# A change to a kernel

A Trainium2 kernel in Tile for eight cores. Each change is traced through the code before it is run; then its result is given, and at the end why.

## The inputs

From the reference program:

~~~python
kernel_name = 'mk_adj_resnorm_d4_adj_256_d4dc5c'
~~~

The reference program's inputs, by name, type and shape, before any split over the cores:

~~~text
x: bfloat16 [4096, 256]
adj: bfloat16 [4096, 4096]
L0_gnn_Wqkv: bfloat16 [256, 768]
L0_gnn_bqkv: bfloat16 [768]
L0_gnn_Wout: bfloat16 [256, 256]
L0_gnn_bout: bfloat16 [256]
L0_gnn_graph_bias: bfloat16 [1, 1, 1]
L1_gnn_W: bfloat16 [256, 256]
L1_gnn_a: bfloat16 [512]
L2_gnn_W: bfloat16 [256, 256]
L2_gnn_b: bfloat16 [256]
L3_gnn_W: bfloat16 [256, 256]
~~~

## The kernel

This version passes the check below.

~~~python
from concourse import bass, mybir, masks
BF = mybir.dt.bfloat16
F32 = mybir.dt.float32
I32 = mybir.dt.int32
ALU = mybir.AluOpType
ACTF = mybir.ActivationFunctionType
AX = mybir.AxisListType
EPS = 1e-5
D_LO, D_HI = 1e-25, 1e30
AB_HI = 30.0
T = 4
R = 8
KV = 516
GROUP = [list(range(R))]
def input_shard_spec():
    return {"adj": (("core_a", "core_b", "hbm"), None)}
def kernel(tc, ins, outs):
    nc = tc.nc
    pid = nc.sync.partition_id()
    pidv = nc.vector.partition_id()
    out = outs[0]
    with tc.sbuf_pool(name="keep", bufs=1) as keep, tc.sbuf_pool(name="work", bufs=2) as work:
        nc.scalar.preload_act_table_set("natural_log_exp_and_others")
        xo = keep.tile([128, T, 256], BF, name="xo")
        nc.sync.dma_start(out=xo[:], in_=ins["x"][bass.ds(pid * 512, 512), :].rearrange("(t p) d -> p t d", p=128))
        wqkv = keep.tile([128, 2, 768], BF, name="wqkv")
        nc.scalar.dma_start(out=wqkv[:], in_=ins["L0_gnn_Wqkv"].rearrange("(k p) n -> p k n", p=128))
        bqk = keep.tile([128, 4], BF, name="bqk")
        bvr = keep.tile([1, 256], BF, name="bvr")
        gb = keep.tile([128, 1], BF, name="gb")
        with nc.allow_non_contiguous_dma(reason="small vectors"):
            nc.scalar.dma_start(out=bqk[:], in_=ins["L0_gnn_bqkv"][0:512].rearrange("(c p) -> p c", p=128))
            nc.scalar.dma_start(out=bvr[:], in_=ins["L0_gnn_bqkv"][512:768].rearrange("(o n) -> o n", o=1))
            nc.scalar.dma_start(out=gb[:], in_=ins["L0_gnn_graph_bias"].rearrange("a b c -> a (b c)").to_broadcast([128, 1]))
        ident = keep.tile([128, 128], BF, name="ident")
        masks.make_identity(nc, ident[:])
        qblk = keep.tile([128, 2, T, 2, 128], BF, name="qblk")
        nc.gpsimd.memset(qblk[:], 0.0)
        a12 = keep.tile([128, 2, 2], BF, name="a12")
        a12s = keep.tile([128, 4], BF, name="a12s")
        bias0 = keep.tile([128, 256], BF, name="bias0")
        bias2 = keep.tile([128, 256], BF, name="bias2")
        wout = keep.tile([128, 2, 256], BF, name="wout")
        w1 = keep.tile([128, 2, 260], BF, name="w1")
        w2n = keep.tile([128, 2, 256], BF, name="w2n")
        w3 = keep.tile([128, 2, 256], BF, name="w3")
        eps = keep.tile([128, 1], F32, name="eps")
        nc.vector.memset(eps[:], EPS)
        onesc = keep.tile([128, 1], BF, name="onesc")
        nc.vector.memset(onesc[:], 1.0)
        onesr = keep.tile([1, 128], BF, name="onesr")
        nc.vector.memset(onesr[:], 1.0)
        bqkf = keep.tile([128, 4], F32, name="bqkf")
        gbf = keep.tile([128, 1], F32, name="gbf")
        adjT = [keep.tile([128, R, 512], BF, name=f"adjT{t}") for t in range(T)]
        kvs = [keep.tile([128, KV], BF, name=f"kvs{t}") for t in range(T)]
        kva = [keep.tile([128, R, KV], BF, name=f"kva{t}") for t in range(T)]
        s1 = [keep.tile([128, 259], BF, name=f"s1_{t}") for t in range(T)]
        e1 = [keep.tile([128, R, 260], BF, name=f"e1_{t}") for t in range(T)]
        s2 = [keep.tile([128, 258], BF, name=f"s2_{t}") for t in range(T)]
        s3 = [keep.tile([128, 256], BF, name=f"s3_{t}") for t in range(T)]
        s4 = [keep.tile([128, 256], BF, name=f"s4_{t}") for t in range(T)]
        cb = keep.tile([128, 512], F32, name="cb")
        eb = keep.tile([128, 512], BF, name="eb")
        xb = keep.tile([128, T, 256], F32, name="xb")
        xn = keep.tile([128, T, 256], BF, name="xn")
        x2p = keep.tile([128, T, 256], F32, name="x2p")
        deg = keep.tile([128, T], F32, name="deg")
        dinv = keep.tile([128, T], F32, name="dinv")
        dinv2 = keep.tile([128, T], F32, name="dinv2")
        av = keep.tile([128, T], F32, name="av")
        w2T = keep.tile([128, 2, 256], BF, name="w2T")
        wa1r = keep.tile([128, 2, 2, 128], BF, name="wa1r")
        bad = keep.tile([128, T], F32, name="bad")
        flag = keep.tile([1, 1], I32, name="flag")
        shared = [a[:] for g in (kva, e1) for a in g]
        adjq = ins["adj"].rearrange("(q p) c -> q p c", p=128)
        outv = out[:, :].rearrange("(r t p) f -> t p r f", r=R, p=128)
        def gather(dst, src, cc, k):
            dst = dst[:, :, 0:src.shape[-1]]
            inc = cc.remote_dma_broadcast_einops(dst, src[:], remote_sem=cc.sems[k], repeat="R p f -> S p R f")
            cc.wait_inc(cc.sems[k], inc, acquire=[dst])
        def rsqrt(o, i, bias):
            nc.scalar.activation(o, i, ACTF.Ln, bias=bias)
            nc.scalar.activation(o, o, ACTF.Exp, scale=-0.5)
        def layernorm(src_ap, dst):
            st = work.tile([128, 6], F32, name="st")
            nc.vector.bn_stats(out=st[:], in_=src_ap)
            mv = work.tile([128, 2], F32, name="mv")
            nc.vector.bn_aggr(out=mv[:], in_=st[:])
            rs = work.tile([128, 1], F32, name="rs")
            rsqrt(rs[:], mv[:, 1:2], eps[:])
            nc.vector.tensor_scalar(out=dst, in0=src_ap, scalar1=mv[:, 0:1], scalar2=rs[:], op0=ALU.subtract, op1=ALU.mult)
        def transposed(psum, src_bf, tag="ep"):
            tp = psum.tile([128, 2, 128], BF, name="xtp", tag=tag, bufs=1)
            for k in range(2):
                nc.tensor.transpose(tp[:, k, :], src_bf[:, k * 128:(k + 1) * 128], ident[:])
            xt = work.tile([128, 2, 128], BF, name="xt")
            nc.scalar.copy(xt[:], tp[:])
            return xt
        def accumulators(ps):
            a = [ps.tile([128, 2, 512], F32, name="accs", tag="S") for i in range(2)]
            return [a[q // 2][:, q % 2, :] for q in range(T)]
        def l0_head(acc, t, slow):
            a4 = acc[:, 0:260].rearrange("p (h c) -> p h c", h=4)
            den = work.tile([128, 4], F32, name="den")
            nc.vector.tensor_copy(den[:], a4[:, :, 64])
            rc = work.tile([128, 4], F32, name="rc")
            nc.vector.reciprocal(rc[:], den[:])
            o = work.tile([128, 4, 64], BF, name="o")
            nc.vector.tensor_tensor(out=o[:], in0=a4[:, :, 0:64], in1=rc[:].unsqueeze(2).to_broadcast([128, 4, 64]), op=ALU.mult)
            if not slow:
                nc.vector.tensor_copy(deg[:, t:t + 1], acc[:, 260:261])
            return den, o
        def l0_epilogue(ps, den, o, t, slow, cc):
            ot = transposed(ps, o[:].rearrange("p h c -> p (h c)"))
            py = ps.tile([128, 256], F32, name="py", tag="ep", bufs=1)
            for k in range(2):
                nc.tensor.matmul(py[:], lhsT=ot[:, k, :], rhs=wout[:, k, :], start=(k == 0), stop=(k == 1))
            y = work.tile([128, 256], F32, name="y")
            nc.vector.tensor_tensor(out=y[:], in0=py[:], in1=xb[:, t, :], op=ALU.add)
            layernorm(y[:], xn[:, t, :])
            x1T = transposed(ps, xn[:, t, :])
            pw = ps.tile([128, 258], F32, name="pw", tag="ep", bufs=1)
            for k in range(2):
                nc.tensor.matmul(pw[:], lhsT=x1T[:, k, :], rhs=w1[:, k, 0:258], start=(k == 0), stop=False, skip_group_check=True)
            for k in range(2):
                nc.tensor.matmul(pw[:, 256:258], lhsT=x1T[:, k, :], rhs=w1[:, k, 258:260], start=False, stop=(k == 1), skip_group_check=True)
            if slow:
                nc.vector.tensor_copy(av[:, t:t + 1], pw[:, 256:257])
                nc.vector.tensor_copy(s1[t][:, 0:256], pw[:, 0:256])
                nc.vector.memset(s1[t][:, 256:257], 1.0)
            else:
                B = work.tile([128, 1], F32, name="B")
                nc.scalar.activation(B[:], pw[:, 257:258], ACTF.Exp)
                nc.vector.tensor_scalar(out=s1[t][:, 0:256], in0=pw[:, 0:256], scalar1=B[:], scalar2=None, op0=ALU.mult)
                nc.scalar.copy(s1[t][:, 256:257], B[:])
            nc.vector.tensor_copy(s1[t][:, 257:258], pw[:, 257:258])
            nc.vector.tensor_tensor(out=s1[t][:, 258:259], in0=pw[:, 257:258], in1=s1[t][:, 257:258], op=ALU.subtract)
            gather(e1[t], s1[t], cc, 4 + t)
            if not slow:
                pb = ps.tile([128, 128], F32, name="pb", tag="ep", bufs=1)
                ok = work.tile([128, 6], F32, name="ok")
                nc.vector.tensor_copy(ok[:, 4:6], pw[:, 256:258])
                nc.vector.tensor_tensor(out=ok[:, 4:6], in0=ok[:, 4:6], in1=ok[:, 4:6], op=ALU.mult)
                nc.vector.tensor_scalar(out=ok[:, 4:6], in0=ok[:, 4:6], scalar1=AB_HI * AB_HI, scalar2=None, op0=ALU.is_lt)
                nc.vector.tensor_scalar(out=ok[:, 0:4], in0=den[:], scalar1=D_LO, scalar2=None, op0=ALU.is_gt)
                nc.vector.scalar_tensor_tensor(out=ok[:, 0:4], in0=den[:], scalar=D_HI, in1=ok[:, 0:4], op0=ALU.is_lt, op1=ALU.mult)
                mn = work.tile([128, 1], F32, name="mn")
                nc.vector.tensor_reduce(out=mn[:], in_=ok[:], op=ALU.min, axis=AX.X)
                nc.vector.tensor_scalar(out=bad[:, t:t + 1], in0=mn[:], scalar1=-1.0, scalar2=1.0, op0=ALU.mult, op1=ALU.add)
                for k in range(2):
                    for x in range(2):
                        nc.tensor.matmul(pb[:], lhsT=wa1r[:, k, x, :], rhs=x1T[:, k, :], start=(k == 0 and x == 0), stop=(k == 1 and x == 1))
                c = slice(t * 128, (t + 1) * 128)
                nc.scalar.activation(eb[:, c], pb[:], ACTF.Exp, scale=-0.8)
                nc.vector.tensor_scalar(out=cb[:, c], in0=pb[:], scalar1=-0.8, scalar2=None, op0=ALU.mult)
        def l1_epilogue(ps, acc, t, cc):
            rc = work.tile([128, 1], F32, name="rc1")
            nc.vector.reciprocal(rc[:], acc[:, 256:257])
            y = work.tile([128, 256], F32, name="y")
            nc.vector.scalar_tensor_tensor(out=y[:], in0=acc[:, 0:256], scalar=rc[:], in1=xn[:, t, :], op0=ALU.mult, op1=ALU.add)
            layernorm(y[:], xn[:, t, :])
            x2T = transposed(ps, xn[:, t, :], ("ep", "tp")[t % 2])
            pz = ps.tile([128, 256], F32, name="pz", tag="acc")
            for k in range(2):
                nc.tensor.matmul(pz[:], lhsT=x2T[:, k, :], rhs=w2T[:, k, :], start=(k == 0), stop=(k == 1))
            nc.vector.tensor_scalar(out=s2[t][:, 0:256], in0=pz[:], scalar1=dinv2[:, t:t + 1], scalar2=None, op0=ALU.mult)
            nc.gpsimd.tensor_copy(s2[t][:, 256:258], bad[:, t:t + 1].to_broadcast([128, 2]))
            gather(kva[t], s2[t], cc, 8 + t)
            nc.gpsimd.tensor_tensor(out=x2p[:, t, :], in0=xn[:, t, :], in1=bias2[:], op=ALU.add)
        def l2_epilogue(ps, acc, t, cc):
            y = work.tile([128, 256], F32, name="y")
            nc.vector.scalar_tensor_tensor(out=y[:], in0=acc[:, 0:256], scalar=dinv2[:, t:t + 1], in1=x2p[:, t, :], op0=ALU.mult, op1=ALU.add)
            layernorm(y[:], xn[:, t, :])
            x3T = transposed(ps, xn[:, t, :], ("ep", "tp")[t % 2])
            pz = ps.tile([128, 256], F32, name="pz", tag="acc")
            for k in range(2):
                nc.tensor.matmul(pz[:], lhsT=x3T[:, k, :], rhs=w3[:, k, :], start=(k == 0), stop=(k == 1))
            nc.vector.tensor_scalar(out=s3[t][:], in0=pz[:], scalar1=dinv[:, t:t + 1], scalar2=None, op0=ALU.mult)
            gather(e1[t], s3[t], cc, 12 + t)
        def l3_epilogue(ps, acc, t, cc):
            hr = work.tile([128, 256], F32, name="hr")
            nc.scalar.activation(hr[:], acc[:, 0:256], ACTF.Relu, scale=dinv[:, t:t + 1])
            y = work.tile([128, 256], F32, name="y")
            nc.vector.tensor_tensor(out=y[:], in0=hr[:], in1=xn[:, t, :], op=ALU.add)
            layernorm(y[:], s4[t][:])
            gather(kva[t], s4[t], cc, 16 + t)
            nc.sync.dma_start(out=outv[t], in_=kva[t][:, :, 0:256])
        def propagate(ps, src, epilogue, cc):
            acc = accumulators(ps)
            def mm(t, q):
                for r in range(R):
                    nc.tensor.matmul(acc[q][:, 0:256], lhsT=adjT[t][:, r, q * 128:(q + 1) * 128], rhs=src[t][:, r, 0:256], start=(t == 0 and r == 0), stop=(t == T - 1 and r == R - 1))
            for t in range(2):
                for q in range(T):
                    mm(t, q)
            for q in range(T):
                for t in range(2, T):
                    mm(t, q)
                epilogue(ps, acc[q], q, cc)
        def tail_layers(ps, cc):
            propagate(ps, kva, l2_epilogue, cc)
            propagate(ps, e1, l3_epilogue, cc)
        with tc.psum_pool(name="ps", bufs=2) as ps, tc.collective(replica_groups=GROUP, shared_outs=shared, sems=20) as cc:
            with tc.sbuf_pool(name="m0p", bufs=1) as m0p:
                m0 = [m0p.tile([128, R, 512], BF, name=f"m0_{t}") for t in range(T)]
                with tc.sbuf_pool(name="l0", bufs=1) as l0:
                    anat = [l0.tile([128, R, T, 128], BF, name="anat", tag="anat", bufs=2) for q in range(T)]
                    def load_adj(eng, q):
                        eng.dma_start(out=anat[q][:].rearrange("p r t c -> p (r t c)"), in_=adjq[q])
                    load_adj(nc.sync, 0)
                    xoT = l0.tile([128, 2, 512], BF, name="xoT")
                    for k in range(2):
                        tp = ps.tile([128, 512], BF, name="tp0", tag="acc")
                        for t in range(T):
                            nc.tensor.transpose(tp[:, t * 128:(t + 1) * 128], xo[:, t, k * 128:(k + 1) * 128], ident[:])
                        nc.vector.tensor_copy(xoT[:, k, :], tp[:])
                    nc.vector.tensor_copy(bqkf[:], bqk[:])
                    pks = []
                    for pr in range(2):
                        pk = ps.tile([128, 512], F32, name="pk", tag="S")
                        for k in range(2):
                            nc.tensor.matmul(pk[:], lhsT=wqkv[:, k, 256 + pr * 128:256 + (pr + 1) * 128], rhs=xoT[:, k, :], start=(k == 0), stop=(k == 1))
                        pks.append(pk)
                    for t in range(T):
                        for pr in range(2):
                            nc.vector.tensor_scalar(out=kvs[t][:, pr * 128:(pr + 1) * 128], in0=pks[pr][:, t * 128:(t + 1) * 128], scalar1=bqkf[:, 2 + pr:3 + pr], scalar2=None, op0=ALU.add)
                        pv = ps.tile([128, 256], F32, name="pv", tag="acc")
                        for k in range(2):
                            nc.tensor.matmul(pv[:], lhsT=xoT[:, k, t * 128:(t + 1) * 128], rhs=wqkv[:, k, 512:768], start=(k == 0), stop=False)
                        nc.tensor.matmul(pv[:], lhsT=onesr[:], rhs=bvr[:], start=False, stop=True)
                        v4 = kvs[t][:, 256:516].rearrange("p (h c) -> p h c", h=4)
                        nc.scalar.copy(v4[:, :, 0:64], pv[:].rearrange("p (h c) -> p h c", h=4))
                        nc.vector.memset(v4[:, :, 64:65], 1.0)
                        gather(kva[t], kvs[t], cc, t)
                    load_adj(nc.gpsimd, 1)
                    nc.vector.tensor_copy(gbf[:], gb[:])
                    for pr in range(2):
                        pq = ps.tile([128, T, 128], F32, name="pq", tag="S")
                        for k in range(2):
                            nc.tensor.matmul(pq[:], lhsT=wqkv[:, k, pr * 128:(pr + 1) * 128], rhs=xoT[:, k, :], start=(k == 0), stop=(k == 1))
                        for hh in range(2):
                            pp = slice(hh * 64, hh * 64 + 64)
                            nc.vector.tensor_scalar(out=qblk[pp, pr, :, hh, :], in0=pq[pp, :, :], scalar1=bqkf[pp, pr:pr + 1], scalar2=None, op0=ALU.add)
                    with nc.allow_non_contiguous_dma(reason="small vectors"):
                        nc.gpsimd.dma_start(out=a12s[:], in_=ins["L1_gnn_a"].rearrange("(c p) -> p c", p=128))
                        nc.gpsimd.dma_start(out=bias0[:], in_=ins["L0_gnn_bout"].rearrange("(o n) -> o n", o=1).to_broadcast([128, 256]))
                        nc.gpsimd.dma_start(out=bias2[:], in_=ins["L2_gnn_b"].rearrange("(o n) -> o n", o=1).to_broadcast([128, 256]))
                    nc.gpsimd.dma_start(out=wout[:], in_=ins["L0_gnn_Wout"].rearrange("(k p) n -> p k n", p=128))
                    nc.gpsimd.dma_start(out=w1[:, :, 0:256], in_=ins["L1_gnn_W"].rearrange("(k p) n -> p k n", p=128))
                    nc.gpsimd.dma_start(out=w2n[:], in_=ins["L2_gnn_W"].rearrange("(k p) n -> p k n", p=128))
                    nc.gpsimd.dma_start(out=w3[:], in_=ins["L3_gnn_W"].rearrange("(k p) n -> p k n", p=128))
                    load_adj(nc.sync, 2)
                    load_adj(nc.sync, 3)
                    def build(q, t):
                        qc = slice(q * 128, (q + 1) * 128)
                        tp = ps.tile([128, R, 128], BF, name="tpa", tag="tp", bufs=1)
                        for r in range(R):
                            nc.tensor.transpose(tp[:, r, :], anat[q][:, r, t, :], ident[:])
                        aT = adjT[t][:, :, qc]
                        nc.vector.tensor_copy(aT, tp[:])
                        ee = l0.tile([128, R, 128], BF, name="ee", bufs=2)
                        nc.scalar.activation(ee[:], tp[:], ACTF.Exp, scale=gbf[:])
                        nz = l0.tile([128, R, 128], BF, name="nz", bufs=2)
                        nc.vector.tensor_scalar(out=nz[:], in0=aT, scalar1=0.0, scalar2=None, op0=ALU.not_equal)
                        mm = l0.tile([128, R, 128], BF, name="mm", bufs=3)
                        nc.vector.tensor_tensor(out=mm[:], in0=ee[:], in1=nz[:], op=ALU.mult)
                        return mm
                    def attend(q, t, acc, mm):
                        qc = slice(q * 128, (q + 1) * 128)
                        for r in range(0, R, 2):
                            S = ps.tile([128, 2, 4, 128], F32, name="S", tag="S")
                            for i in range(2):
                                for pr in range(2):
                                    nc.tensor.matmul(S[:, i, 2 * pr:2 * pr + 2, :], lhsT=kva[t][:, r + i, pr * 128:(pr + 1) * 128], rhs=qblk[:, pr, q, :, :], start=True, stop=True, skip_group_check=True)
                            pe = l0.tile([128, 2, 4, 128], BF, name="pe", bufs=3)
                            nc.scalar.activation(pe[:], S[:], ACTF.Exp, scale=0.125)
                            pm = l0.tile([128, 2, 4, 128], BF, name="pm", bufs=3)
                            nc.vector.tensor_tensor(out=pm[:], in0=pe[:], in1=mm[:, r:r + 2, :].unsqueeze(2).to_broadcast([128, 2, 4, 128]), op=ALU.mult)
                            for i in range(2):
                                first, last = (t == 0 and r + i == 0), (t == T - 1 and r + i == R - 1)
                                for hd in range(4):
                                    nc.tensor.matmul(acc[:, hd * 65:(hd + 1) * 65], lhsT=pm[:, i, hd, :], rhs=kva[t][:, r + i, 256 + hd * 65:256 + (hd + 1) * 65], start=(first and hd == 0), stop=last, skip_group_check=True)
                                nc.tensor.matmul(acc[:, 260:261], lhsT=adjT[t][:, r + i, qc], rhs=onesc[:], start=False, stop=last, skip_group_check=True)
                        nc.vector.tensor_scalar(out=m0[t][:, :, qc], in0=adjT[t][:, :, qc], scalar1=0.0, scalar2=None, op0=ALU.is_gt)
                        if t == q:
                            own = m0[t][:, bass.ds(pidv, 1), qc]
                            nc.vector.tensor_tensor(out=own, in0=own, in1=ident[:].unsqueeze(1), op=ALU.max)
                    def later_weights():
                        for t in range(T):
                            nc.gpsimd.tensor_tensor(out=xb[:, t, :], in0=xo[:, t, :], in1=bias0[:], op=ALU.add)
                        nc.vector.tensor_copy(a12[:], a12s[:].rearrange("p (s k) -> p k s", s=2))
                        w1T = l0.tile([128, 2, 256], BF, name="w1T")
                        for (src, dst) in ((w1, w1T), (w2n, w2T)):
                            tp = ps.tile([128, 2, 256], BF, name="tpw", tag="ep", bufs=1)
                            for a in range(2):
                                for b in range(2):
                                    nc.tensor.transpose(tp[:, b, a * 128:(a + 1) * 128], src[:, a, b * 128:(b + 1) * 128], ident[:])
                            nc.vector.tensor_copy(dst[:], tp[:])
                        for k in range(2):
                            pa = ps.tile([128, 2], F32, name="pa", tag="ep", bufs=1)
                            for c in range(2):
                                nc.tensor.matmul(pa[:], lhsT=w1T[:, c, k * 128:(k + 1) * 128], rhs=a12[:, c, :], start=(c == 0), stop=(c == 1))
                            nc.vector.tensor_copy(w1[:, k, 256:258], pa[:])
                            nc.vector.tensor_tensor(out=w1[:, k, 258:260], in0=pa[:], in1=w1[:, k, 256:258], op=ALU.subtract)
                            for x in range(2):
                                nc.vector.tensor_copy(wa1r[:, k, x, :], w1[:, k, 256 + 2 * x:257 + 2 * x].to_broadcast([128, 128]))
                    steps = [(q, t) for q in range(T) for t in range(T)]
                    mms = {steps[0]: build(*steps[0])}
                    pending = None
                    for n, (q, t) in enumerate(steps):
                        if t == 0:
                            acc = ps.tile([128, 261], F32, name="acc", tag="acc")
                        if n + 1 < len(steps):
                            mms[steps[n + 1]] = build(*steps[n + 1])
                        attend(q, t, acc, mms.pop((q, t)))
                        if (q, t) == (0, 2):
                            later_weights()
                        if t == 1 and pending:
                            l0_epilogue(ps, *pending, q - 1, False, cc)
                        if t == T - 1:
                            pending = l0_head(acc, q, False)
                    l0_epilogue(ps, *pending, T - 1, False, cc)
                rsqrt(dinv[:], deg[:], 0.0)
                zz = work.tile([128, T], F32, name="zz")
                nc.vector.tensor_scalar(out=zz[:], in0=deg[:], scalar1=0.0, scalar2=None, op0=ALU.is_equal)
                dd = work.tile([128, T], F32, name="dd")
                nc.vector.tensor_tensor(out=dd[:], in0=deg[:], in1=zz[:], op=ALU.add)
                rsqrt(dd[:], dd[:], 0.0)
                nc.vector.tensor_scalar(out=zz[:], in0=zz[:], scalar1=-1.0, scalar2=1.0, op0=ALU.mult, op1=ALU.add)
                nc.vector.tensor_tensor(out=dinv2[:], in0=dd[:], in1=zz[:], op=ALU.mult)
                with tc.sbuf_pool(name="l1", bufs=1, reuse_waits="tile") as l1:
                    acc = accumulators(ps)
                    fac = []
                    for t in range(T):
                        bb = l1.tile([128, R], F32, name="bb", tag=f"bb{t}")
                        nc.vector.tensor_tensor(out=bb[:], in0=e1[t][:, :, 257], in1=e1[t][:, :, 258], op=ALU.add)
                        Ff = l1.tile([128, R], F32, name="Ff", tag=f"Ff{t}")
                        nc.scalar.activation(Ff[:], bb[:], ACTF.Exp, scale=-0.8)
                        lf = l1.tile([128, R], F32, name="lf", tag=f"lf{t}")
                        nc.vector.tensor_scalar(out=lf[:], in0=bb[:], scalar1=-0.8, scalar2=None, op0=ALU.mult)
                        fac.append((Ff, lf))
                    def weights(t, r, q0, q1, name, bufs):
                        Ff, lf = fac[t]
                        c, n = slice(q0 * 128, q1 * 128), (q1 - q0) * 128
                        pf = l1.tile([128, 2, n], BF, name="pf", tag="pf", bufs=4)
                        for i in range(2):
                            if (r + i) % 3 == 1:
                                rl = l1.tile([128, n], F32, name="rl", tag="rl", bufs=2)
                                nc.scalar.activation(rl[:], cb[:, c], ACTF.Relu, bias=lf[:, r + i:r + i + 1])
                                nc.scalar.activation(pf[:, i, :], rl[:], ACTF.Exp)
                            else:
                                nc.vector.tensor_scalar(out=pf[:, i, :], in0=eb[:, c], scalar1=Ff[:, r + i:r + i + 1], scalar2=1.0, op0=ALU.mult, op1=ALU.max)
                        pm = l1.tile([128, 2, n], BF, name=name, tag=name, bufs=bufs)
                        nc.vector.tensor_tensor(out=pm[:], in0=pf[:], in1=m0[t][:, r:r + 2, c], op=ALU.mult)
                        return pm
                    def mm1(q, pm, q0, t, r, start=False, stop=False):
                        nc.tensor.matmul(acc[q][:, 0:257], lhsT=pm[:, r % 2, (q - q0) * 128:(q - q0 + 1) * 128], rhs=e1[t][:, r, 0:257], start=start, stop=stop)
                    for (t, q0, q1) in ((0, 0, 3), (0, 3, 4), (1, 0, 4)):
                        for r2 in range(0, R, 2):
                            pm = weights(t, r2, q0, q1, "pm1", 3)
                            for r in (r2, r2 + 1):
                                for q in range(q0, q1):
                                    mm1(q, pm, q0, t, r, start=(t == 0 and r == 0))
                    for h in range(2):
                        pms = {(t, r): weights(t, r, 2 * h, 2 * h + 2, "pm2", 9) for t in range(2, T) for r in range(0, R, 2)}
                        for q in range(2 * h, 2 * h + 2):
                            for t in range(2, T):
                                for r in range(R):
                                    mm1(q, pms[t, r - r % 2], 2 * h, t, r, stop=(t == T - 1 and r == R - 1))
                            l1_epilogue(ps, acc[q], q, cc)
            tail_layers(ps, cc)
~~~

## The check

Each version is built for the chip and then run in the instruction-level simulator with its race detector on. The run must end, and the outputs must be finite and agree with the reference within bounds. A version can fail by a data race, a semaphore race, a deadlock, NaN or inf, wrong values, a read of memory that it has not written, or a refusal by the build. The simulator fills memory that was never written with NaN and refuses most reads of bytes that still belong to an earlier tile. Tile gives a tile its slot at its first write; tiles of one tag take their slots in the order in which the code first writes them, while other ready work may be reordered; a deadlock over slots is found when the kernel is built.

## Change 1, to the kernel above

~~~diff
--- before.py
+++ after.py
@@ -20,22 +20,18 @@
     pidv = nc.vector.partition_id()
     out = outs[0]
     with tc.sbuf_pool(name="keep", bufs=1) as keep, tc.sbuf_pool(name="work", bufs=2) as work:
+        ET = mybir.EngineType
+        early = tc.manual_schedule(engines={ET.PE, ET.Activation, ET.DVE, ET.Pool, ET.SP})
+        early.__enter__()
         nc.scalar.preload_act_table_set("natural_log_exp_and_others")
         xo = keep.tile([128, T, 256], BF, name="xo")
         nc.sync.dma_start(out=xo[:], in_=ins["x"][bass.ds(pid * 512, 512), :].rearrange("(t p) d -> p t d", p=128))
         wqkv = keep.tile([128, 2, 768], BF, name="wqkv")
-        nc.scalar.dma_start(out=wqkv[:], in_=ins["L0_gnn_Wqkv"].rearrange("(k p) n -> p k n", p=128))
         bqk = keep.tile([128, 4], BF, name="bqk")
         bvr = keep.tile([1, 256], BF, name="bvr")
         gb = keep.tile([128, 1], BF, name="gb")
-        with nc.allow_non_contiguous_dma(reason="small vectors"):
-            nc.scalar.dma_start(out=bqk[:], in_=ins["L0_gnn_bqkv"][0:512].rearrange("(c p) -> p c", p=128))
-            nc.scalar.dma_start(out=bvr[:], in_=ins["L0_gnn_bqkv"][512:768].rearrange("(o n) -> o n", o=1))
-            nc.scalar.dma_start(out=gb[:], in_=ins["L0_gnn_graph_bias"].rearrange("a b c -> a (b c)").to_broadcast([128, 1]))
         ident = keep.tile([128, 128], BF, name="ident")
-        masks.make_identity(nc, ident[:])
         qblk = keep.tile([128, 2, T, 2, 128], BF, name="qblk")
-        nc.gpsimd.memset(qblk[:], 0.0)
         a12 = keep.tile([128, 2, 2], BF, name="a12")
         a12s = keep.tile([128, 4], BF, name="a12s")
         bias0 = keep.tile([128, 256], BF, name="bias0")
@@ -114,13 +110,17 @@
             return den, o
         def l0_epilogue(ps, den, o, t, slow, cc):
             ot = transposed(ps, o[:].rearrange("p h c -> p (h c)"))
+            yield
             py = ps.tile([128, 256], F32, name="py", tag="ep", bufs=1)
             for k in range(2):
                 nc.tensor.matmul(py[:], lhsT=ot[:, k, :], rhs=wout[:, k, :], start=(k == 0), stop=(k == 1))
             y = work.tile([128, 256], F32, name="y")
             nc.vector.tensor_tensor(out=y[:], in0=py[:], in1=xb[:, t, :], op=ALU.add)
+            yield
             layernorm(y[:], xn[:, t, :])
+            yield
             x1T = transposed(ps, xn[:, t, :])
+            yield
             pw = ps.tile([128, 258], F32, name="pw", tag="ep", bufs=1)
             for k in range(2):
                 nc.tensor.matmul(pw[:], lhsT=x1T[:, k, :], rhs=w1[:, k, 0:258], start=(k == 0), stop=False, skip_group_check=True)
@@ -133,15 +133,23 @@
             else:
                 B = work.tile([128, 1], F32, name="B")
                 nc.scalar.activation(B[:], pw[:, 257:258], ACTF.Exp)
+                nc.scalar.copy(s1[t][:, 256:257], B[:])
                 nc.vector.tensor_scalar(out=s1[t][:, 0:256], in0=pw[:, 0:256], scalar1=B[:], scalar2=None, op0=ALU.mult)
-                nc.scalar.copy(s1[t][:, 256:257], B[:])
             nc.vector.tensor_copy(s1[t][:, 257:258], pw[:, 257:258])
             nc.vector.tensor_tensor(out=s1[t][:, 258:259], in0=pw[:, 257:258], in1=s1[t][:, 257:258], op=ALU.subtract)
             gather(e1[t], s1[t], cc, 4 + t)
             if not slow:
-                pb = ps.tile([128, 128], F32, name="pb", tag="ep", bufs=1)
                 ok = work.tile([128, 6], F32, name="ok")
                 nc.vector.tensor_copy(ok[:, 4:6], pw[:, 256:258])
+                yield
+                pb = ps.tile([128, 128], F32, name="pb", tag="ep", bufs=1)
+                for k in range(2):
+                    for x in range(2):
+                        nc.tensor.matmul(pb[:], lhsT=wa1r[:, k, x, :], rhs=x1T[:, k, :], start=(k == 0 and x == 0), stop=(k == 1 and x == 1))
+                c = slice(t * 128, (t + 1) * 128)
+                nc.scalar.activation(eb[:, c], pb[:], ACTF.Exp, scale=-0.8)
+                nc.vector.tensor_scalar(out=cb[:, c], in0=pb[:], scalar1=-0.8, scalar2=None, op0=ALU.mult)
+                yield
                 nc.vector.tensor_tensor(out=ok[:, 4:6], in0=ok[:, 4:6], in1=ok[:, 4:6], op=ALU.mult)
                 nc.vector.tensor_scalar(out=ok[:, 4:6], in0=ok[:, 4:6], scalar1=AB_HI * AB_HI, scalar2=None, op0=ALU.is_lt)
                 nc.vector.tensor_scalar(out=ok[:, 0:4], in0=den[:], scalar1=D_LO, scalar2=None, op0=ALU.is_gt)
@@ -149,12 +157,7 @@
                 mn = work.tile([128, 1], F32, name="mn")
                 nc.vector.tensor_reduce(out=mn[:], in_=ok[:], op=ALU.min, axis=AX.X)
                 nc.vector.tensor_scalar(out=bad[:, t:t + 1], in0=mn[:], scalar1=-1.0, scalar2=1.0, op0=ALU.mult, op1=ALU.add)
-                for k in range(2):
-                    for x in range(2):
-                        nc.tensor.matmul(pb[:], lhsT=wa1r[:, k, x, :], rhs=x1T[:, k, :], start=(k == 0 and x == 0), stop=(k == 1 and x == 1))
-                c = slice(t * 128, (t + 1) * 128)
-                nc.scalar.activation(eb[:, c], pb[:], ACTF.Exp, scale=-0.8)
-                nc.vector.tensor_scalar(out=cb[:, c], in0=pb[:], scalar1=-0.8, scalar2=None, op0=ALU.mult)
+            yield
         def l1_epilogue(ps, acc, t, cc):
             rc = work.tile([128, 1], F32, name="rc1")
             nc.vector.reciprocal(rc[:], acc[:, 256:257])
@@ -209,40 +212,111 @@
                     anat = [l0.tile([128, R, T, 128], BF, name="anat", tag="anat", bufs=2) for q in range(T)]
                     def load_adj(eng, q):
                         eng.dma_start(out=anat[q][:].rearrange("p r t c -> p (r t c)"), in_=adjq[q])
+                    nc.scalar.dma_start(out=wqkv[:], in_=ins["L0_gnn_Wqkv"].rearrange("(k p) n -> p k n", p=128))
+                    with nc.allow_non_contiguous_dma(reason="small vectors"):
+                        nc.scalar.dma_start(out=bqk[:], in_=ins["L0_gnn_bqkv"][0:512].rearrange("(c p) -> p c", p=128))
+                        nc.scalar.dma_start(out=bvr[:], in_=ins["L0_gnn_bqkv"][512:768].rearrange("(o n) -> o n", o=1))
+                        nc.scalar.dma_start(out=gb[:], in_=ins["L0_gnn_graph_bias"].rearrange("a b c -> a (b c)").to_broadcast([128, 1]))
                     load_adj(nc.sync, 0)
+                    masks.make_identity(nc, ident[:])
+                    nc.gpsimd.memset(qblk[:], 0.0)
+                    for t in range(T):
+                        nc.vector.memset(kvs[t][:, 256:516].rearrange("p (h c) -> p h c", h=4)[:, :, 64:65], 1.0)
                     xoT = l0.tile([128, 2, 512], BF, name="xoT")
                     for k in range(2):
-                        tp = ps.tile([128, 512], BF, name="tp0", tag="acc")
+                        tp = ps.tile([128, 512], BF, name="tp0", tag="tp")
                         for t in range(T):
                             nc.tensor.transpose(tp[:, t * 128:(t + 1) * 128], xo[:, t, k * 128:(k + 1) * 128], ident[:])
-                        nc.vector.tensor_copy(xoT[:, k, :], tp[:])
+                        (nc.vector.tensor_copy if k == 0 else nc.scalar.copy)(xoT[:, k, :], tp[:])
                     nc.vector.tensor_copy(bqkf[:], bqk[:])
+                    nc.vector.tensor_copy(gbf[:], gb[:])
+                    steps = [(q, t) for q in range(T) for t in range(T)]
+                    items = [(q, t, r) for (q, t) in steps for r in range(0, R, 2)]
+                    tps, ees, nzs, mms, Ss, pes, pms, accs = {}, {}, {}, {}, {}, {}, {}, {}
+                    def b_transpose(n):
+                        if n < len(steps):
+                            q, t = steps[n]
+                            tps[n] = ps.tile([128, R, 128], BF, name="tpa", tag="tp")
+                            for r in range(R):
+                                nc.tensor.transpose(tps[n][:, r, :], anat[q][:, r, t, :], ident[:])
+                    def b_copy(n):
+                        if n < len(steps):
+                            q, t = steps[n]
+                            nc.vector.tensor_copy(adjT[t][:, :, q * 128:(q + 1) * 128], tps[n][:])
+                    def b_exp(n):
+                        if n < len(steps):
+                            ees[n] = l0.tile([128, R, 128], BF, name="ee", bufs=2)
+                            nc.scalar.activation(ees[n][:], tps[n][:], ACTF.Exp, scale=gbf[:])
+                    def b_nonzero(n):
+                        if n < len(steps):
+                            q, t = steps[n]
+                            nzs[n] = l0.tile([128, R, 128], BF, name="nz", bufs=2)
+                            nc.vector.tensor_scalar(out=nzs[n][:], in0=adjT[t][:, :, q * 128:(q + 1) * 128], scalar1=0.0, scalar2=None, op0=ALU.not_equal)
+                    def b_mask(n):
+                        if n < len(steps):
+                            mms[n] = l0.tile([128, R, 128], BF, name="mm", bufs=2)
+                            nc.vector.tensor_tensor(out=mms[n][:], in0=ees.pop(n)[:], in1=nzs.pop(n)[:], op=ALU.mult)
+                    def b_mask1(n):
+                        q, t = steps[n]
+                        qc = slice(q * 128, (q + 1) * 128)
+                        nc.gpsimd.tensor_scalar(out=m0[t][:, :, qc], in0=adjT[t][:, :, qc], scalar1=0.0, scalar2=None, op0=ALU.is_gt)
+                    def scores(n):
+                        if n < len(items):
+                            q, t, r = items[n]
+                            Ss[n] = ps.tile([128, 2, 4, 128], F32, name="S", tag="S")
+                            for i in range(2):
+                                for pr in range(2):
+                                    nc.tensor.matmul(Ss[n][:, i, 2 * pr:2 * pr + 2, :], lhsT=kva[t][:, r + i, pr * 128:(pr + 1) * 128], rhs=qblk[:, pr, q, :, :], start=True, stop=True, skip_group_check=True)
+                    def expo(n):
+                        pes[n] = l0.tile([128, 2, 4, 128], BF, name="pe", bufs=3)
+                        nc.scalar.activation(pes[n][:], Ss.pop(n)[:], ACTF.Exp, scale=0.125)
+                    def mask(n):
+                        q, t, r = items[n]
+                        pms[n] = l0.tile([128, 2, 4, 128], BF, name="pm", bufs=3)
+                        nc.vector.tensor_tensor(out=pms[n][:], in0=pes.pop(n)[:], in1=mms[n // 4][:, r:r + 2, :].unsqueeze(2).to_broadcast([128, 2, 4, 128]), op=ALU.mult)
+                    def values(n):
+                        q, t, r = items[n]
+                        if t == 0 and r == 0:
+                            accs[q] = ps.tile([128, 261], F32, name="acc", tag="acc", bufs=1)
+                        acc, pm = accs[q], pms.pop(n)
+                        for i in range(2):
+                            first, last = (t == 0 and r + i == 0), (t == T - 1 and r + i == R - 1)
+                            for hd in range(4):
+                                nc.tensor.matmul(acc[:, hd * 65:(hd + 1) * 65], lhsT=pm[:, i, hd, :], rhs=kva[t][:, r + i, 256 + hd * 65:256 + (hd + 1) * 65], start=(first and hd == 0), stop=last, skip_group_check=True)
+                            nc.tensor.matmul(acc[:, 260:261], lhsT=adjT[t][:, r + i, q * 128:(q + 1) * 128], rhs=onesc[:], start=False, stop=last, skip_group_check=True)
                     pks = []
                     for pr in range(2):
                         pk = ps.tile([128, 512], F32, name="pk", tag="S")
                         for k in range(2):
                             nc.tensor.matmul(pk[:], lhsT=wqkv[:, k, 256 + pr * 128:256 + (pr + 1) * 128], rhs=xoT[:, k, :], start=(k == 0), stop=(k == 1))
                         pks.append(pk)
-                    for t in range(T):
+                    def own_kv(t):
                         for pr in range(2):
                             nc.vector.tensor_scalar(out=kvs[t][:, pr * 128:(pr + 1) * 128], in0=pks[pr][:, t * 128:(t + 1) * 128], scalar1=bqkf[:, 2 + pr:3 + pr], scalar2=None, op0=ALU.add)
-                        pv = ps.tile([128, 256], F32, name="pv", tag="acc")
+                        pv = ps.tile([128, 256], F32, name="pv", tag="ep", bufs=1)
                         for k in range(2):
                             nc.tensor.matmul(pv[:], lhsT=xoT[:, k, t * 128:(t + 1) * 128], rhs=wqkv[:, k, 512:768], start=(k == 0), stop=False)
                         nc.tensor.matmul(pv[:], lhsT=onesr[:], rhs=bvr[:], start=False, stop=True)
                         v4 = kvs[t][:, 256:516].rearrange("p (h c) -> p h c", h=4)
                         nc.scalar.copy(v4[:, :, 0:64], pv[:].rearrange("p (h c) -> p h c", h=4))
-                        nc.vector.memset(v4[:, :, 64:65], 1.0)
                         gather(kva[t], kvs[t], cc, t)
-                    load_adj(nc.gpsimd, 1)
-                    nc.vector.tensor_copy(gbf[:], gb[:])
-                    for pr in range(2):
-                        pq = ps.tile([128, T, 128], F32, name="pq", tag="S")
+                    def own_q(pr):
+                        pq = ps.tile([128, T, 128], F32, name="pq", tag="acc", bufs=1)
                         for k in range(2):
                             nc.tensor.matmul(pq[:], lhsT=wqkv[:, k, pr * 128:(pr + 1) * 128], rhs=xoT[:, k, :], start=(k == 0), stop=(k == 1))
                         for hh in range(2):
                             pp = slice(hh * 64, hh * 64 + 64)
-                            nc.vector.tensor_scalar(out=qblk[pp, pr, :, hh, :], in0=pq[pp, :, :], scalar1=bqkf[pp, pr:pr + 1], scalar2=None, op0=ALU.add)
+                            if hh == 0:
+                                nc.vector.tensor_scalar(out=qblk[pp, pr, :, hh, :], in0=pq[pp, :, :], scalar1=bqkf[pp, pr:pr + 1], scalar2=None, op0=ALU.add)
+                            else:
+                                nc.scalar.activation(qblk[pp, pr, :, hh, :], pq[pp, :, :], ACTF.Identity, bias=bqkf[pp, pr:pr + 1])
+                    own_kv(0)
+                    own_q(0)
+                    own_kv(1)
+                    own_q(1)
+                    own_kv(2)
+                    own_kv(3)
+                    load_adj(nc.gpsimd, 1)
                     with nc.allow_non_contiguous_dma(reason="small vectors"):
                         nc.gpsimd.dma_start(out=a12s[:], in_=ins["L1_gnn_a"].rearrange("(c p) -> p c", p=128))
                         nc.gpsimd.dma_start(out=bias0[:], in_=ins["L0_gnn_bout"].rearrange("(o n) -> o n", o=1).to_broadcast([128, 256]))
@@ -251,42 +325,6 @@
                     nc.gpsimd.dma_start(out=w1[:, :, 0:256], in_=ins["L1_gnn_W"].rearrange("(k p) n -> p k n", p=128))
                     nc.gpsimd.dma_start(out=w2n[:], in_=ins["L2_gnn_W"].rearrange("(k p) n -> p k n", p=128))
                     nc.gpsimd.dma_start(out=w3[:], in_=ins["L3_gnn_W"].rearrange("(k p) n -> p k n", p=128))
-                    load_adj(nc.sync, 2)
-                    load_adj(nc.sync, 3)
-                    def build(q, t):
-                        qc = slice(q * 128, (q + 1) * 128)
-                        tp = ps.tile([128, R, 128], BF, name="tpa", tag="tp", bufs=1)
-                        for r in range(R):
-                            nc.tensor.transpose(tp[:, r, :], anat[q][:, r, t, :], ident[:])
-                        aT = adjT[t][:, :, qc]
-                        nc.vector.tensor_copy(aT, tp[:])
-                        ee = l0.tile([128, R, 128], BF, name="ee", bufs=2)
-                        nc.scalar.activation(ee[:], tp[:], ACTF.Exp, scale=gbf[:])
-                        nz = l0.tile([128, R, 128], BF, name="nz", bufs=2)
-                        nc.vector.tensor_scalar(out=nz[:], in0=aT, scalar1=0.0, scalar2=None, op0=ALU.not_equal)
-                        mm = l0.tile([128, R, 128], BF, name="mm", bufs=3)
-                        nc.vector.tensor_tensor(out=mm[:], in0=ee[:], in1=nz[:], op=ALU.mult)
-                        return mm
-                    def attend(q, t, acc, mm):
-                        qc = slice(q * 128, (q + 1) * 128)
-                        for r in range(0, R, 2):
-                            S = ps.tile([128, 2, 4, 128], F32, name="S", tag="S")
-                            for i in range(2):
-                                for pr in range(2):
-                                    nc.tensor.matmul(S[:, i, 2 * pr:2 * pr + 2, :], lhsT=kva[t][:, r + i, pr * 128:(pr + 1) * 128], rhs=qblk[:, pr, q, :, :], start=True, stop=True, skip_group_check=True)
-                            pe = l0.tile([128, 2, 4, 128], BF, name="pe", bufs=3)
-                            nc.scalar.activation(pe[:], S[:], ACTF.Exp, scale=0.125)
-                            pm = l0.tile([128, 2, 4, 128], BF, name="pm", bufs=3)
-                            nc.vector.tensor_tensor(out=pm[:], in0=pe[:], in1=mm[:, r:r + 2, :].unsqueeze(2).to_broadcast([128, 2, 4, 128]), op=ALU.mult)
-                            for i in range(2):
-                                first, last = (t == 0 and r + i == 0), (t == T - 1 and r + i == R - 1)
-                                for hd in range(4):
-                                    nc.tensor.matmul(acc[:, hd * 65:(hd + 1) * 65], lhsT=pm[:, i, hd, :], rhs=kva[t][:, r + i, 256 + hd * 65:256 + (hd + 1) * 65], start=(first and hd == 0), stop=last, skip_group_check=True)
-                                nc.tensor.matmul(acc[:, 260:261], lhsT=adjT[t][:, r + i, qc], rhs=onesc[:], start=False, stop=last, skip_group_check=True)
-                        nc.vector.tensor_scalar(out=m0[t][:, :, qc], in0=adjT[t][:, :, qc], scalar1=0.0, scalar2=None, op0=ALU.is_gt)
-                        if t == q:
-                            own = m0[t][:, bass.ds(pidv, 1), qc]
-                            nc.vector.tensor_tensor(out=own, in0=own, in1=ident[:].unsqueeze(1), op=ALU.max)
                     def later_weights():
                         for t in range(T):
                             nc.gpsimd.tensor_tensor(out=xb[:, t, :], in0=xo[:, t, :], in1=bias0[:], op=ALU.add)
@@ -298,6 +336,7 @@
                                 for b in range(2):
                                     nc.tensor.transpose(tp[:, b, a * 128:(a + 1) * 128], src[:, a, b * 128:(b + 1) * 128], ident[:])
                             nc.vector.tensor_copy(dst[:], tp[:])
+                            yield
                         for k in range(2):
                             pa = ps.tile([128, 2], F32, name="pa", tag="ep", bufs=1)
                             for c in range(2):
@@ -306,22 +345,48 @@
                             nc.vector.tensor_tensor(out=w1[:, k, 258:260], in0=pa[:], in1=w1[:, k, 256:258], op=ALU.subtract)
                             for x in range(2):
                                 nc.vector.tensor_copy(wa1r[:, k, x, :], w1[:, k, 256 + 2 * x:257 + 2 * x].to_broadcast([128, 128]))
-                    steps = [(q, t) for q in range(T) for t in range(T)]
-                    mms = {steps[0]: build(*steps[0])}
-                    pending = None
-                    for n, (q, t) in enumerate(steps):
-                        if t == 0:
-                            acc = ps.tile([128, 261], F32, name="acc", tag="acc")
-                        if n + 1 < len(steps):
-                            mms[steps[n + 1]] = build(*steps[n + 1])
-                        attend(q, t, acc, mms.pop((q, t)))
-                        if (q, t) == (0, 2):
-                            later_weights()
-                        if t == 1 and pending:
-                            l0_epilogue(ps, *pending, q - 1, False, cc)
-                        if t == T - 1:
-                            pending = l0_head(acc, q, False)
-                    l0_epilogue(ps, *pending, T - 1, False, cc)
+                            yield
+                    b_transpose(0)
+                    b_exp(0)
+                    b_copy(0)
+                    b_nonzero(0)
+                    b_mask(0)
+                    b_transpose(1)
+                    scores(0)
+                    load_adj(nc.sync, 2)
+                    load_adj(nc.sync, 3)
+                    extra = None
+                    for n, (q, t, r) in enumerate(items):
+                        st, i = n // 4, n % 4
+                        scores(n + 1)
+                        expo(n)
+                        if n > 0:
+                            values(n - 1)
+                        if n > 0 and n % 16 == 0:
+                            den, o = l0_head(accs[q - 1], q - 1, False)
+                            extra = l0_epilogue(ps, den, o, q - 1, False, cc)
+                        mask(n)
+                        if i == 0:
+                            b_copy(st + 1)
+                        elif i == 1:
+                            b_exp(st + 1)
+                            b_transpose(st + 2)
+                            b_nonzero(st + 1)
+                        elif i == 2:
+                            b_mask(st + 1)
+                        else:
+                            b_mask1(st)
+                            if t == q:
+                                own = m0[t][:, bass.ds(pidv, 1), q * 128:(q + 1) * 128]
+                                nc.vector.tensor_tensor(out=own, in0=own, in1=ident[:].unsqueeze(1), op=ALU.max)
+                        if n == 8:
+                            extra = later_weights()
+                        if extra and n % 16 != 0:
+                            next(extra, None)
+                    values(len(items) - 1)
+                    early.__exit__(None, None, None)
+                    for _ in l0_epilogue(ps, *l0_head(accs[T - 1], T - 1, False), T - 1, False, cc):
+                        pass
                 rsqrt(dinv[:], deg[:], 0.0)
                 zz = work.tile([128, T], F32, name="zz")
                 nc.vector.tensor_scalar(out=zz[:], in0=deg[:], scalar1=0.0, scalar2=None, op0=ALU.is_equal)
~~~

### Trace

**Step 1. Hunks in order.**
- Hunk 1 enters `tc.manual_schedule` over PE, Activation, DVE, Pool and SP, and moves the `wqkv`, `bqk`, `bvr`, `gb`, `ident` and `qblk` writes down.
- Hunks 2 to 4 make `l0_epilogue` a generator, put the copy of `B` before the scaling, and move `pb` with its `eb`/`cb` reads ahead of most of the `ok` work.
- Hunk 5 puts `tp0` on tag `"tp"`, pipelines the attention over 64 items, gives `pq` and `acc` `bufs=1` on tag `"acc"`, gives `tpa` the default of 2, puts `pv` on `"ep"`, moves `m0` to GpSimd, and sends half of `qblk` to ScalarE with `Identity`.
- Hunks 6 to 8 make `later_weights` a generator, reorder the loads and write the main loop. `early.__exit__` comes before the last epilogue.

**Step 2. Moved first writes.** Does every reader still follow its writer?
- `ident` is written by `masks.make_identity` before the `tp0` transposes.
- `qblk` is zeroed before `own_q`, which overwrites the two diagonal blocks.
- `bqk` and `gb` are loaded before the copies to `bqkf` and `gbf`.
- The ones column of each `kvs[t]` is written by the early `nc.vector.memset`. `own_kv` later writes only `0:64` of each head and then gathers.
- No reader precedes its writer here.

**Step 3. Operands.**
- `ACTF.Identity` on `pq[64:128]` has output and bias at partition 64. The Trainium skill (ScalarE: Activation LUTs) says cheap functions, identity among them, are in every set.
- The second half of `xoT` is a ScalarE read of bf16 PSUM, and reads may be any dtype.
- GpSimd `tensor_scalar` in `b_mask1` reads `adjT` and writes `m0`, both in SBUF, so the ban on GpSimd in PSUM is not touched.
- The diagonal `max` on VectorE overlaps `b_mask1`'s output. Tile sees both accesses and orders them.

**Step 4. Loop trips.** Prologue: transpose 0, exp, copy, nonzero, mask 0, transpose 1, `scores(0)`.
- n=0: `scores(1)`, `expo(0)`, `mask(0)` with `mms[0]`, `b_copy(1)`.
- n=1: `scores(2)`, `expo(1)`, `values(0)` allocating `accs[0]`, `mask(1)`, `b_exp(1)`, `b_transpose(2)`, `b_nonzero(1)`.
- n=2: `b_mask(1)`, ready for `mask(4)`.
- n=16: `values(15)` closes q=0, then `l0_head` reads it. At n=17 `values(16)` opens `accs[1]`.
- n=63: `scores(64)` is guarded and `b_mask1(15)` runs. `values(63)` follows the loop.

All 16 `m0` blocks and 64 items are covered.

**Step 5. Slots under fixed order.** Can a claim wait on a release that is behind it on the same queue?
- `S`, two slots: the `pk` tiles are last read in `own_kv(3)`, before `scores(0)`. `scores(n+1)` takes S(n-1)'s slot after `expo(n-1)`.
- `tp`, two slots: `b_transpose(st+2)` follows `b_copy(st)` and `b_exp(st)`.
- `acc`, one slot: `pq` 0 is read before `pq` 1 is written, and each accumulator is read by `l0_head` one trip before the next is written.
- `mm`, two slots: `b_mask(st+1)` reuses mm(st-1), whose last `mask` was at 4·st-1.
- `ep`, one slot: `pw` is last read by the copy into `ok[:, 4:6]`, just before the `yield` that precedes `pb`. `later_weights` finishes at n=11, and the first epilogue begins at n=17.

Each wait points backward in the code.

**Step 6. The forward wait.** `load_adj(nc.sync, 2)` needs `anat[0]`, whose last read is `b_transpose(3)` at n=5. `load_adj(nc.sync, 3)` needs `anat[1]`, last read by `b_transpose(7)` at n=21. SP therefore blocks while PE goes on.

Could PE need something queued on SP behind the loads? Gathers 0 to 3 are issued before them. The gather into `e1[0]` is in the fifth `next`, also at n=21 but after `b_transpose(7)`, and no PE work in this phase reads `e1`. So whichever engine carries the gather, no cycle forms if the manual order is held engine by engine. The definition of `manual_schedule` is not among the printed lines.

**Step 7. Generators.** `l0_epilogue` has seven yields on the fast path. From n=17 the seventh `next` is at n=23 and runs `bad`. Fifteen calls are available per q, and the last q is drained by a `for`. `later_weights` has four yields, called at n=8 to 11, so `xb`, `w1[:, :, 256:260]`, `wa1r` and `w2T` are written before n=18. `den` has two buffers and is next written at n=32. Nothing is left unrun.

**Step 8. Accumulation flags.** `acc` sets `start` only on the first head of t=0, r=0, which clears the bank's bits over all quadrants written. The other heads and column 260 then overwrite, as the skill's PSUM page describes for disjoint columns. Reusing one bank for each q keeps this true, since each q's first matmul sets `start` again; `l0_head` has finished reading the old sums first. `pw` keeps its matmuls unchanged.

**Step 9. Remote overwrite.** `gather(kva[t], s2[t])` lands on peers. Sending `s2` follows arrival of every core's `e1[3]`, and `s1[3]` depends on `accs[3]`, after all that core's `kva` reads on PE. The pipelining keeps that chain.

**Step 10. Bank count.** Early: S 2×2 banks, tp 2, acc 1, ep 1, making 8. In the tail, `pz` with tag `"acc"` has no `bufs` (default 2), while `transposed` asks for `bufs=1` on `"tp"`: S 4, acc 2, tp 1, ep 1, again 8. Does the builder keep the maximum of each tag over the whole pool? That would be 9 banks against 8, and a refusal. If the count is taken for each tile and slots come from a free pool, both phases fit exactly. No printed line fixes how mixed `bufs` on one tag is treated, and the Trainium skill does not say. The code itself shows an even swap, one bank moved from acc to tp and back.

**Step 11. SBUF.** `mm` drops from three buffers to two, and no other tile grows. No space fault arises.

**Step 12. Weighing.** Dataflow, indices, slot order and generator completion all close. The riskiest wait under the fixed order is that of `anat[2]` and `anat[3]`, written ahead of their release, closed because PE needs nothing queued on SP behind the loads. The open point is the mixed `bufs` on `"acc"` and `"tp"`, which would end as a build refusal if it failed. With no fault shown by the printed lines, the forecast is a pass, held with moderate confidence.

Verdict before the run: it passes the check (chance of passing: 62 in 100).

### Result

The version was refused by the build.

~~~text
AssertionError: In a pool, same tags must have the same bufs, align_bytes and offset, but bufs 2 != 1 or align_bytes 32 != 32 or offset None != None for acc
~~~

## Trying a fix

Step 10 named this open point: on tag `acc`, the message's 2 is the pool default that both `pz` tiles take, and its 1 is the `bufs=1` of `pq` and `acc`. Tag `tp` has the same slip, 2 in `tp0` and `tpa` but 1 in `transposed`. Each tag needs one count.

~~~diff
--- before.py
+++ after.py
@@ -89,5 +89,5 @@
             nc.vector.tensor_scalar(out=dst, in0=src_ap, scalar1=mv[:, 0:1], scalar2=rs[:], op0=ALU.subtract, op1=ALU.mult)
         def transposed(psum, src_bf, tag="ep"):
-            tp = psum.tile([128, 2, 128], BF, name="xtp", tag=tag, bufs=1)
+            tp = psum.tile([128, 2, 128], BF, name="xtp", tag=tag, bufs=1 if tag == "ep" else 2)
             for k in range(2):
                 nc.tensor.transpose(tp[:, k, :], src_bf[:, k * 128:(k + 1) * 128], ident[:])
@@ -166,5 +166,5 @@
             layernorm(y[:], xn[:, t, :])
             x2T = transposed(ps, xn[:, t, :], ("ep", "tp")[t % 2])
-            pz = ps.tile([128, 256], F32, name="pz", tag="acc")
+            pz = ps.tile([128, 256], F32, name="pz", tag="acc", bufs=1)
             for k in range(2):
                 nc.tensor.matmul(pz[:], lhsT=x2T[:, k, :], rhs=w2T[:, k, :], start=(k == 0), stop=(k == 1))
@@ -178,5 +178,5 @@
             layernorm(y[:], xn[:, t, :])
             x3T = transposed(ps, xn[:, t, :], ("ep", "tp")[t % 2])
-            pz = ps.tile([128, 256], F32, name="pz", tag="acc")
+            pz = ps.tile([128, 256], F32, name="pz", tag="acc", bufs=1)
             for k in range(2):
                 nc.tensor.matmul(pz[:], lhsT=x3T[:, k, :], rhs=w3[:, k, :], start=(k == 0), stop=(k == 1))
~~~

Every tag of `ps` now has one count: `S` 2 slots of two banks, `tp` 2, `acc` 1, `ep` 1, which is 8 banks. Each `pz` is read by its own `tensor_scalar` before the next is written, so one slot forms no cycle. The refusal may have hidden a fault in the manual order, such as the `anat` loads that wait on SP, and that keeps the forecast moderate. Chance of passing: 69 in 100.

The patched version passed the check.

The run confirms that the three edited lines together close the refusal, and the patched version passes; it was not run on a chip. No line was tested alone. The patch cures the fault for the check. It gives up the second `pz` slot, so each `pz` waits for the read of the one before it. Keeping `acc` at 2 and `tp` at 1 also makes 8 banks, but takes back the change's second `tpa` slot.

## Why change 1 failed

The message states the deciding rule: in one pool, all tiles of a tag must have the same `bufs`, and a tile that names none takes the pool's default. In the first kernel every `"acc"` tile took that default and every `"tp"` tile had `bufs=1`, so no tag was mixed.

On a chip. The build refuses this version, so no program exists and nothing reaches a chip.

The trace in hindsight. Step 10 saw the mixed counts on both tags, then asked only whether the total would be 9 banks or 8, and called the change "an even swap, one bank moved from acc to tp and back". That assumes a tag's slot count can change within one pool, and no printed line supports this.

The printed code pointed the other way. In the first kernel each tag in `ps` carries one count, with `bufs=1` repeated on each `"ep"` and `"tp"` tile. Change 1 is the first to break that, on two tags. Under a maximum the sum was 9 against 8, so one of the step's two readings already ended in a refusal.

Step 12 weighed this as an open point and still forecast a pass. The trips and yields recounted in steps 4, 6 and 7 hold.

To carry over. When a change sets or drops `bufs` on a pool tag, list every tile of that tag in the pool, including those in helpers the diff does not touch, and check that all have the same count, the pool's default included. The message asks the same of `align_bytes` and `offset`.
